# A change to a kernel

A Trainium2 kernel in raw Bass. Each change is traced through the code before it is run; then its result is given, and at the end why.

## The inputs

From the reference program:

~~~python
kernel_name = 'mk_seq_postln_d1_jaxref_r4_5e6651'
_drawn_inputs = setup_inputs
def setup_inputs(seed: int=0):
    np.random.seed(seed)
    _w = jnp.asarray
    def _L0_attn_setup():
        import math
        import jax, jax.numpy as jnp
        import numpy as np
        B, S, DIM, HEADS = (1, 512, 256, 16)
        HEAD_DIM = DIM // HEADS
        key = jax.random.key(seed)
        ks = jax.random.split(key, 6)
        scale = DIM ** (-0.5)
        x = jax.random.normal(ks[0], (B, S, DIM), jnp.float32)
        wq = jax.random.normal(ks[1], (DIM, DIM), jnp.float32) * scale
        wk = jax.random.normal(ks[2], (DIM, DIM), jnp.float32) * scale
        wv = jax.random.normal(ks[3], (DIM, DIM), jnp.float32) * scale
        wo = jax.random.normal(ks[4], (DIM, DIM), jnp.float32) * scale
        pope_bias = -jax.random.uniform(ks[5], (HEADS, HEAD_DIM), jnp.float32) * 3.0
        return {'x': x, 'wq': wq, 'wk': wk, 'wv': wv, 'wo': wo, 'pope_bias': pope_bias}
    _L0_attn_in = _L0_attn_setup()
    def _L0_ffn_setup():
        import math
        import jax, jax.numpy as jnp
        import numpy as np
        D_MODEL = 256
        D_HIDDEN = 1024
        N_EXPERTS = 8
        TOP_K = 2
        CAPACITY_FACTOR = 1.25
        key = jax.random.key(seed)
        ks = jax.random.split(key, 8)
        s = 0.02
        x = jax.random.normal(ks[0], (4, 512, D_MODEL), dtype=jnp.float32)
        router_w = jax.random.normal(ks[1], (D_MODEL, N_EXPERTS), dtype=jnp.float32) * s
        router_b = jnp.zeros((N_EXPERTS,), dtype=jnp.float32)
        w1 = jax.random.normal(ks[2], (N_EXPERTS, D_MODEL, D_HIDDEN), dtype=jnp.float32) * s
        b1 = jnp.zeros((N_EXPERTS, D_HIDDEN), dtype=jnp.float32)
        w2 = jax.random.normal(ks[3], (N_EXPERTS, D_HIDDEN, D_MODEL), dtype=jnp.float32) * s
        b2 = jnp.zeros((N_EXPERTS, D_MODEL), dtype=jnp.float32)
        return {'x': x, 'router_w': router_w, 'router_b': router_b, 'w1': w1, 'b1': b1, 'w2': w2, 'b2': b2}
    _L0_ffn_in = _L0_ffn_setup()
    _d = {'L0_attn_x': _L0_attn_in['x'], 'L0_attn_wq': _L0_attn_in['wq'], 'L0_attn_wk': _L0_attn_in['wk'], 'L0_attn_wv': _L0_attn_in['wv'], 'L0_attn_wo': _L0_attn_in['wo'], 'L0_attn_pope_bias': _L0_attn_in['pope_bias'], 'L0_ffn_router_w': _L0_ffn_in['router_w'], 'L0_ffn_router_b': _L0_ffn_in['router_b'], 'L0_ffn_w1': _L0_ffn_in['w1'], 'L0_ffn_b1': _L0_ffn_in['b1'], 'L0_ffn_w2': _L0_ffn_in['w2'], 'L0_ffn_b2': _L0_ffn_in['b2']}
    _x0 = _d['L0_attn_x']
    _d['L0_attn_x'] = jax.random.normal(jax.random.fold_in(jax.random.key(seed), 1), (4, 1024, 256), dtype=_x0.dtype)
    del _x0
    return _d
def setup_inputs(seed=0):
    import zlib
    import numpy as np
    out = dict(_drawn_inputs(seed))
    spreads = {'L0_ffn_router_b': (0.0, 0.473), 'L0_ffn_b1': (0.0, 0.8), 'L0_ffn_b2': (0.0, 0.4)}
    factors = {}
    for name, (base, spread) in spreads.items():
        noise = np.random.default_rng([zlib.crc32(name.encode()), seed]).standard_normal(out[name].shape)
        drawn = base * np.exp(spread * noise) if base else spread * noise
        out[name] = jnp.asarray(drawn.astype(out[name].dtype))
    for name, factor in factors.items():
        out[name] = (out[name] * factor).astype(out[name].dtype)
    return out
~~~

## The kernel

This version passes the check below. Parts that the changes do not touch are left out, as marked.

~~~python
from contextlib import ExitStack
import concourse.bass as bass
from concourse import mybir
F32 = mybir.dt.float32
F32R = mybir.dt.float32r
BF16 = mybir.dt.bfloat16
I32 = mybir.dt.int32
ALU = mybir.AluOpType
ACT = mybir.ActivationFunctionType
AX = mybir.AxisListType
P = 128
BATCH, SEQ, DIM, HEADS = 4, 1024, 256, 16
HD = DIM // HEADS
EXPERTS, HIDDEN = 8, 1024
# ... lines 15 to 19 left out
KC = DIM // P
TB = SEQ // P
GH = 4
GROUPS = HEADS // GH
HALF = SEQ // 2
# ... lines 25 to 31 left out
HK = HIDDEN // P
CH = CAP // 2
GATES = DIM
TOKEN = DIM + EXPERTS
WIDE = TOKEN + 1
OOB = 2 * SLOTS
def misc_schedule():
# ... lines 39 to 51 left out
    for b in range(BATCH - 1):
        s0 = STEPS * GROUPS * b
        for i in range(4):
            put(s0 + (22, 30, 38, 46)[i], ("qk", 2 * b + 2, i))
            put(s0 + (54, 62, 70, 78)[i], ("qk", 2 * b + 3, i))
        for i in range(TB):
            put(s0 + (33, 34, 35, 41, 42, 43, 49, 50)[i], ("v", b + 1, i))
        for c, s in ((2 * b + 2, s0 + 56), (2 * b + 3, s0 + 84)):
            put(s, ("norms", c))
# ... lines 61 to 82 left out
def build(nc, x_d, xT_d, wq_d, wk_d, wv_d, wo_d, bias_d, wr_d, br_d, w1_d, b1_d, w2_d, b2_d,
          trig_d, ident_d, tri_d, blocks_d, rev_d, base_d, blank_d, number_d, wop_d, woz_d, tile_d, out):
# ... lines 85 to 92 left out
    split_d = nc.dram_tensor("split_scratch", (2, BATCH, 2, HEADS, 2 * HD, SEQ), F32).ap()
    disp_d = nc.dram_tensor("dispatched", (SLOTS, WIDE), F32).ap()
    sum_d = nc.dram_tensor("sum_scratch", (TOKENS + CAP, DIM), F32).ap()
    with ExitStack() as both:
        sb2 = lambda name, shape, dt=F32: both.enter_context(nc.sbuf_tensor(name, shape, dt))
        ident = sb2("ident", [P, P])
        area_k = sb2("area_k", [P, KC * 2 * SEQ])
        area_q = sb2("area_q", [P, 2, 2, SEQ], F32R)
        area_s = sb2("area_s", [P, 2 * 2 * 2 * HALF], F32R)
        areas = (area_k, area_q, area_s)
        attention(nc, jobs, soft_at, number, first, last, x_d, xT_d, wq_d, wk_d, wv_d, wo_d, bias_d, wr_d,
                  br_d, trig_d, ident_d, tri_d, blocks_d, rev_d, base_d, blank_d, number_d, wop_d, woz_d, w1_d,
                  w2_d, split_d, disp_d, sum_d, ident, areas)
# ... lines 106 to 113 left out
def attention(nc, jobs, soft_at, number, first, last, x_d, xT_d, wq_d, wk_d, wv_d, wo_d, bias_d, wr_d, br_d,
              trig_d, ident_d, tri_d, blocks_d, rev_d, base_d, blank_d, number_d, wop_d, woz_d, w1_d, w2_d,
              split_d, disp_d, sum_d, ident, areas):
    with ExitStack() as ctx:
        sb = lambda name, shape, dt=F32: ctx.enter_context(nc.sbuf_tensor(name, shape, dt))
        sem = lambda name: ctx.enter_context(nc.semaphore(name))
        area_k, area_q, area_s = areas
        qtrig = sb("qtrig", [P, 2, SEQ])[:]
        ktrig = area_k[:].rearrange("p (k t n) -> p k t n", k=KC, t=2)
        raw1, raw2, w1s, w2s = weight_views(areas)
        wqk = sb("wqk", [P, 2, KC, DIM])
        wv = sb("wv", [P, KC, TOKEN])
# ... lines 126 to 128 left out
        wr = sb("wr", [P, KC, EXPERTS])
# ... lines 130 to 133 left out
        square = sb("square", [P, 4, HALF], BF16)
# ... lines 135 to 138 left out
        ang = sb("ang", [P, 6, KC])
        xT = sb("xT", [P, KC, SEQ])[:]
        raws = [sb(f"raw{i}", [P, HALF]) for i in range(2)]
        softs = [sb(f"soft{i}", [P, HALF]) for i in range(2)]
        embs = [sb(f"emb{i}", [P, 2, HALF]) for i in range(2)]
        split = [area_s[:, 4 * HALF * i:4 * HALF * (i + 1)].rearrange("p (s t n) -> p s t n", s=2, t=2)
# ... lines 145 to 148 left out
        stacks = [area_q[:], sb("stacks1", [P, 2, 2, SEQ], F32R)[:]]
        qst, kst = [[stack[:, qk] for stack in stacks] for qk in range(2)]
        row_ones = sb("row_ones", [P, P], F32R)
        row_maxs = [sb(f"row_max{i}", [P, SEQ], F32R) for i in range(2)]
        val = [sb(f"val{i}", [P, TB, HEADS, HD + 1]) for i in range(2)]
        NPB, NSB = 4, 3
        prob = [sb(f"prob{i}", [P, 2 * HALF]) for i in range(NPB)]
        oraw = sb("oraw", [P, HALF])
        oden = sb("oden", [P, HALF])
        tri_f, blocks_f = oraw[:, 0:P], oraw[:, P:2 * P]
        onorm = sb("onorm", [P, HALF])
        aTs = [sb(f"aT{i}", [P, KC, SEQ]) for i in range(2)]
# ... lines 161 to 168 left out
        before = sb("before", [P, EXPERTS], BF16)
        scatter_idx = sb("scatter_idx", [P, 2, TB], I32)
        gmax = sb("gmax", [P, 2 * GH * TB])
        gneg = sb("gneg", [P, GH * TB])
        grow = sb("grow", [GH * TB, P], F32R)
        spsum = [ctx.enter_context(nc.psum_tensor(f"spsum{i}", [P, 2, HALF], F32)) for i in range(NSB)]
        opsum = ctx.enter_context(nc.psum_tensor("opsum", [P, HALF], F32))
        misc = ctx.enter_context(nc.psum_tensor("misc", [P, HALF], F32))
        s_bias, s_krow = sem("s_bias"), sem("s_krow")
        s_wv = sem("s_wv")
# ... lines 179 to 185 stand in the diff
        s_blank, s_w0, s_whi = sem("s_blank"), sem("s_w0"), sem("s_whi")
        s_chain = sem("s_chain")
        s_actchain = sem("s_actchain")
        s_angle, s_sin = sem("s_angle"), sem("s_sin")
# ... lines 190 to 196 stand in the diff
        s_fill = [sem(f"s_fill{i}") for i in range(2)]
        s_score, s_exp, s_pv = sem("s_score"), sem("s_exp"), sem("s_pv")
        s_ofree, s_norm, s_aT, s_last = sem("s_ofree"), sem("s_onorm"), sem("s_aT"), sem("s_last_tile")
        s_scaled, s_cross = sem("s_scaled"), [sem(f"s_cross{n}") for n in range(2)]
# ... lines 201 to 204 left out
        GEN = 2 * GH * TB
# ... lines 206 to 209 left out
        banks = [misc, *(b[:, n, :] for b in spsum for n in range(2))]
        def bank(job):
            n = number[job]
            if n < early:
                kind, _, i = (*job, 0)[:3]
                if (kind, i) == ("v", TB - 1):
                    return opsum
                return banks[{"qk": i, "v": (4, 5, 6, 0, 1, 4, 5)[i % 7], "norms": 2, "count": 3}[kind]]
            return banks[(n - late) % len(banks)] if n >= late else misc
        def last_bank(t):
            n = t - TB // 2
            return spsum[(2, 0)[n // 2]][:, n % 2, :]
        def jobs_at(s):
# ... lines 223 to 228 stand in the diff
            return softplus_at(s - 1)
        def sums_at(s, part):
            if s in [NSTEP - n * TB + (1, 1, 2)[part] for n in (1, 2)]:
                return s // TB - 1
            s -= (2, 3, 5)[part]
# ... lines 234 to 244 left out
            return None
        def filled(eng, grp):
            if grp == NG - 1:
                for n in range(2):
# ... lines 249 to 261 stand in the diff
            eng.wait_ge(s_hi, u + 1)
            eng.wait_ge(s_split, u + 1)
            for part in range(2):
                eng.dma_start(split_d[qk, b, part, 8 * ct:8 * ct + 8, :, HALF * half:HALF * (half + 1)]
                              .rearrange("h (d t) n -> (h d) t n", t=2),
                              split[u % 2][:, part].bitcast(F32)
                              ).then_inc(s_store[i] if c else s_first[i], 16)
        def write_x1(eng, u, done):
            b, t0, t1 = UNITS[u]
            eng.wait_ge(s_x1, rows_ready[u + 1])
            eng.dma_start(sum_d[b * SEQ + P * t0:b * SEQ + P * t1].rearrange("(t p) d -> p t d", p=P),
                          ress[b % 2][:, t0:t1, 0:DIM]).then_inc(done, 16)
        @block.sync
        def _(sp):
            sp.dma_start(ang[:, 0, :], bias_d).then_inc(s_bias, 16)
# ... lines 277 to 284 stand in the diff
            sp.dma_start(tri_f[:], tri_d).then_inc(s_const, 16)
            sp.dma_start(blocks_f[:], blocks_d).then_inc(s_const, 16)
            sp.dma_start(ident[:], ident_d).then_inc(s_const, 16)
            sp.dma_start(woT[:, :, 0:DIM], wo_d).then_inc(s_const, 16)
            sp.dma_start(br[:], br_d.to_broadcast((P, EXPERTS))).then_inc(s_const, 16)
            sp.dma_start(blank[:], blank_d).then_inc(s_blank, 16)
            sp.dma_start(rev[:].rearrange("p t e -> p (t e)"), rev_d).then_inc(s_const, 16)
# ... lines 292 to 306 stand in the diff
                    stored(sp, grp // 2, i)
                if grp >= 2:
                    sp.wait_ge(s_score, 2 * STEPS * (grp - 1))
                for qk in range(2):
                    for part in range(2):
                        sp.dma_start(stacks[par][:, qk, part].bitcast(F32),
                                     split_d[qk, b, part, h0:h0 + GH].rearrange("h r n -> (h r) n")
                                     ).then_inc(s_fill[par], 16)
                add_maxima(grp)
            def fill_crossed():
                grp, par = NG - 1, (NG - 1) % 2
                b, h0 = grp // GROUPS, GH * (grp % GROUPS)
                for i in range(4):
                    stored(sp, grp // 2, i)
                sp.wait_ge(s_score, 2 * STEPS * (grp - 1))
                for n in range(2):
                    cols = slice(HALF * n, HALF * (n + 1))
                    for qk in range(2):
                        for part in range(2):
                            sp.dma_start(stacks[par][:, qk, part, cols].bitcast(F32),
                                         split_d[qk, b, part, h0:h0 + GH, :, cols].rearrange("h r n -> (h r) n")
                                         ).then_inc(s_cross[n], 16)
                add_maxima(grp)
            def add_maxima(grp):
                sp.wait_ge(s_flag, grp // 2 + 1)
                flag = sp.value_load(flags[0:1, grp // 2:grp // 2 + 1], min_val=0, max_val=P)
                with sp.If(flag > 0):
                    sp.wait_ge(g_free, (GEN + 2) * (grp + 1))
                    for j in range(GH):
                        sp.dma_start(row_maxs[grp % 2][ROWS * j:ROWS * j + 1].bitcast(F32),
                                     grow[TB * j:TB * (j + 1)].bitcast(F32)).then_inc(g_row, 16)
                with sp.Else():
                    sp.sem_inc(g_row, 16 * GH)
            def gather_heads(blk):
# ... lines 341 to 343 left out
                if b >= 2 and blk % (2 * GROUPS) == 0:
                    sp.wait_ge(s_full, number["tile", b - 2, TB - 1] + 1)
                for j in range(GH):
# ... lines 347 to 356 stand in the diff
                b = grp // GROUPS
                if grp == NG - 2:
                    fill_crossed()
# ... lines 360 to 366 left out
                if grp % GROUPS == 0 and b < BATCH - 1:
                    sp.wait_ge(s_full, number["qk", 2 * b + 1, 3] + 1)
# ... lines 369 to 374 left out
                if grp == NG - 1:
                    sp.wait_ge(s_hi, NG * 2)
# ... lines 377 to 384 left out
        def _(pool):
            pool.memset(row_ones[:].bitcast(F32), 1.0).then_inc(s_krow, 1)
            for i in range(2):
                pool.memset(val[i][:, :, :, HD:HD + 1], 1.0)
# ... lines 389 to 393 left out
            def clear_slots():
                pool.wait_ge(s_blank, 16)
                pool.dma_start(disp_d.rearrange("(t p) d -> p t d", p=P),
                               blank[:].unsqueeze(1).to_broadcast((P, SLOTS // P, WIDE))
                               ).then_inc(s_zero, 16)
                pool.dma_start(sum_d[TOKENS:].rearrange("(t p) d -> p t d", p=P),
                               blank[:, 0:DIM].unsqueeze(1).to_broadcast((P, ST, DIM))
                               ).then_inc(s_zero, 16)
            def split_rest(c, i):
                u = 4 * c + i
                raw = raws[u % 2]
                pool.wait_ge(s_raw, u + 1)
                pool.wait_ge(s_full, number["norms", c - 1] + 1)
                pool.tensor_tensor(square[:, i], raw[:], raw[:], ALU.mult).then_inc(s_square, 1)
                pool.wait_ge(s_hi, u + 1)
                pool.tensor_tensor(split[u % 2][:, 1], embs[u % 2][:], split[u % 2][:, 0].bitcast(F32),
                                   ALU.subtract).then_inc(s_split, 1)
                store(pool, c, i)
# ... lines 412 to 433 left out
                        scatter_rows(u, t, k)
            def normalise(blk):
                if blk:
# ... lines 437 to 442 stand in the diff
                if s == 12:
                    clear_slots()
                if (blk := sums_at(s, 2)) is not None:
# ... lines 446 to 458 left out
        def _(act):
# ... lines 460 to 462 left out
                ins.then_inc(s_actchain, 1)
                act.wait_ge(s_actchain, done[0])
            act.wait_ge(s_angle, 1)
# ... lines 466 to 476 stand in the diff
                chained(act.activation(soft[:], soft[:], ACT.Exp, scale=-1.0 if u < 4 else 1.0))
                act.activation(soft[:], soft[:], ACT.Ln, bias=1.0).then_inc(s_soft, 1)
            def first_square(u):
                act.wait_ge(s_raw, u + 1)
                act.activation(square[:, u], raw_of(u)[:], ACT.Square).then_inc(s_square, 1)
            def first_values(i):
                act.wait_ge(s_full, number["v", 0, i] + 1)
                act.wait_ge(s_clear, 1)
                src = bank(("v", 0, i))
                act.copy(xlog[:, 0, i], src[:, DIM:TOKEN])
# ... lines 487 to 510 stand in the diff
                chained(act.activation(lnt[:, 1, t0:t1], lnt[:, 0, t0:t1], ACT.Ln))
                act.activation(lnt[:, 2, t0:t1], lnt[:, 1, t0:t1], ACT.Exp, scale=-0.5).then_inc(s_rstd, 1)
            def weight_halves():
                act.wait_ge(s_w0, 32)
                for i in range(4):
                    stored(act, NG // 2 - 1, i)
                act.copy(w1s[:, 0], raw1).then_inc(s_whi, 1)
                act.wait_ge(s_score, 2 * (NSTEP - TB))
                act.copy(w2s[:, 0], raw2).then_inc(s_whi, 1)
# ... lines 520 to 524 left out
            for s in range(last + 1):
                if s < NSTEP:
                    for u in (2 * s, 2 * s + 1):
# ... lines 528 to 530 left out
                        act.activation(prob[u % NPB][:], spsum[u % NSB][:].rearrange("p a n -> p (a n)"),
                                       ACT.Exp, scale=HD ** -0.5).then_inc(s_exp, 1)
                for u in softplus_at(s):
                    softplus(u)
# ... lines 535 to 549 left out
        def _(pe):
            def begin(job):
                n, kind, i = number[job], job[0], job[-1]
                if n >= late:
                    pe.wait_ge(s_free, max(n - len(banks) + 1, late))
# ... lines 555 to 560 left out
                elif kind in ("norms", "count"):
                    pe.wait_ge(s_free, 3 if kind == "norms" else 4)
# ... lines 563 to 567 left out
            def run(job):
                kind, c, i = (*job, 0)[:3]
                misc = bank(job)
                begin(job)
                if kind == "qk":
                    ct, qk, half = c % KC, i % 2, i // 2
                    pe.wait_ge(s_wqk[qk], 16)
                    x_loaded(c // KC, half)
                    for k in range(KC):
                        ins = pe.matmul(misc[:], wqk[:, qk, k, P * ct:P * (ct + 1)],
                                        xT[:, k, HALF * half:HALF * (half + 1)],
                                        start=k == 0, stop=k == KC - 1)
                elif kind == "v":
                    pe.wait_ge(s_wv, 16)
                    pe.wait_ge(s_centred, 1)
                    x_loaded(c, i // (TB // 2))
                    for k in range(KC):
                        ins = pe.matmul(misc[:, 0:TOKEN], xT[:, k, P * i:P * (i + 1)], wv[:, k, :],
                                        start=k == 0, stop=k == KC - 1)
                elif kind == "norms":
# ... lines 588 to 595 left out
                elif kind == "fold":
                    pe.wait_ge(s_wop, 32)
                    for k in range(KC + 1):
                        for d in range(KC):
                            ins = pe.matmul(misc[:, EXPERTS * k:EXPERTS * (k + 1)], wop[:, d, P * k:P * (k + 1)],
                                            wv[:, d, DIM:], start=d == 0, stop=d == KC - 1)
                elif kind == "tile":
                    b = UNITS[c][0]
                    pe.wait_ge(s_aT, 16 * GH * (2 * GROUPS * (b + 1) if b < BATCH - 1 else 2 * NG - 2))
# ... lines 605 to 607 left out
                elif kind == "place":
# ... lines 609 to 612 left out
                    for t in range(t0, t1 - 1):
                        pe.matmul(pos[:, t - t0 + 1:, :], ones[:],
                                  mask[:, t:t + 1, :].to_broadcast((P, t1 - 1 - t, EXPERTS)),
                                  start=False, stop=False)
                    ins = pe.matmul(pos, ones[:],
                                    before[:].unsqueeze(1).to_broadcast((P, t1 - t0, EXPERTS)),
                                    start=False, stop=True)
                ins.then_inc(s_full, 1)
            def group(grp, shifted):
# ... lines 622 to 626 left out
                    for g in groups:
                        row_maxima(g, s0)
                else:
                    for g in groups:
# ... lines 631 to 637 stand in the diff
                        filled(pe, 0)
                    if s == NSTEP - 3 * TB and not shifted:
                        pe.wait_ge(s_cross[0], 64)
                    if s == NSTEP - 3 * TB + TB // 2 and not shifted:
# ... lines 642 to 661 left out
            def row_maxima(grp, s0):
# ... lines 663 to 666 left out
                for j in range(GH):
                    rows = slice(ROWS * j, ROWS * (j + 1))
                    for t in range(TB):
                        for half in range(2):
# ... lines 671 to 673 left out
                            for i, (a, b) in enumerate(TERMS):
                                ins = pe.matmul(misc[:], qst[par][rows, a, P * t:P * (t + 1)],
                                                kst[par][rows, b, HALF * half:HALF * (half + 1)],
# ... lines 677 to 679 left out
                pe.transpose(misc[0:GH * TB, 0:P], gneg[:], ident[:]).then_inc(g_full, 1)
                pe.wait_ge(g_row, 16 * GH * (grp + 1))
                pe.wait_ge(s_krow, 1)
            def scores(s, shifted):
                (grp, qh), kt = ORDER[s // TB], s % TB
                par = grp % 2
                cols = slice(HALF * qh, HALF * (qh + 1))
                for i, (a, b) in enumerate(TERMS):
                    for j in range(GH):
                        rows, u = slice(ROWS * j, ROWS * (j + 1)), 2 * s + j // 2
                        if i == 0 and j % 2 == 0 and u >= NSB:
                            pe.wait_ge(s_exp, u - NSB + 1)
                        ins = pe.matmul(spsum[u % NSB][:, j % 2, :], kst[par][rows, a, P * kt:P * (kt + 1)],
                                        qst[par][rows, b, cols], start=i == 0,
# ... lines 694 to 696 left out
                if shifted:
                    for j in range(GH):
                        u = 2 * s + j // 2
                        ins = pe.matmul(spsum[u % NSB][:, j % 2, :], row_ones[ROWS * j:ROWS * j + 1],
                                        row_maxs[par][ROWS * j:ROWS * j + 1, cols], start=False, stop=True)
                        if j % 2 == 1:
                            ins.then_inc(s_score, 1)
            def values(s):
                (grp, _), kt = ORDER[s // TB], s % TB
                b, h0 = grp // GROUPS, GH * (grp % GROUPS)
# ... lines 707 to 711 left out
                for j in range(GH):
                    ins = pe.matmul(opsum[32 * j:32 * j + HD + 1, :], val[b % 2][:, kt, h0 + j, :],
                                    prob[(2 * s + j // 2) % NPB][:, HALF * (j % 2):HALF * (j % 2 + 1)],
                                    start=kt == 0, stop=kt == TB - 1)
                ins.then_inc(s_pv, 1)
            def last_tokens(t):
                tok = slice(P * t, P * (t + 1))
                pe.wait_ge(s_aT, 16 * GH * (2 * NG - 4))
# ... lines 720 to 722 left out
            def last_heads(t):
                if t > TB // 2:
                    last_tokens(t)
                pe.wait_ge(s_aT, 16 * GH * (2 * NG - 1))
                tok = slice(P * t, P * (t + 1))
                pe.matmul(last_bank(t)[:, 0:TOKEN], aTs[1][0:P // 2, 1, tok], woT[0:P // 2, 1, :],
                          start=False, stop=False)
            def last_group(t):
                n = t - TB // 2
                pe.wait_ge(s_norm, 2 * NG + n // 2)
                pe.matmul(last_bank(t)[:, 0:TOKEN], onorm[:, P * n:P * (n + 1)], woz[:], start=False, stop=True
# ... lines 734 to 745 stand in the diff
                            filled(pe, s // STEPS)
                        choose(s // STEPS)
                    continue
                if s == NSTEP:
# ... lines 750 to 770 left out
        def _(dve):
            links = [0]
            def link(ins):
                links[0] += 1
                ins.then_inc(s_chain, 1)
                dve.wait_ge(s_chain, links[0])
            counts = {}
            def tell(ins, s):
                counts[s.name] = counts.get(s.name, 0) + 1
                ins.then_inc(s, 1)
                dve.wait_ge(s, counts[s.name])
            dve.wait_ge(s_bias, 16)
            link(dve.tensor_scalar(ang[:, 1, :], ang[:, 0, :], -2 * PI, 0.0, ALU.max, ALU.min))
# ... lines 784 to 792 stand in the diff
            link(dve.tensor_scalar(ang[:, 4, :], ang[:, 4, :], -1.0, None, ALU.mult))
            def key_angles(ct, cols):
                cosb, sinb, nsinb = ang[:, 4, ct:ct + 1], ang[:, 5, ct:ct + 1], ang[:, 3, ct:ct + 1]
                for t, first_factor in ((0, nsinb), (1, sinb)):
                    link(dve.tensor_scalar(ktrig[:, ct, t, cols], qtrig[:, 1 - t, cols], first_factor, None,
                                           ALU.mult))
                    link(dve.scalar_tensor_tensor(ktrig[:, ct, t, cols], qtrig[:, t, cols], cosb,
# ... lines 800 to 806 stand in the diff
            def first_product(u):
                qk, half = u % 2, u // 2
                table = ktrig[:, 0] if qk else qtrig
# ... lines 810 to 851 stand in the diff
                u = 4 * c + i
                raw, soft = raws[u % 2], softs[u % 2]
                dve.wait_ge(s_soft, u + 1)
                tell(dve.scalar_tensor_tensor(raw[:], raw[:], 0.0, soft[:], ALU.max, ALU.add), s_raw)
                encode(c, i)
            def encode(c, i):
                ct, qk, half = c % KC, i % 2, i // 2
                u = 4 * c + i
                raw = raw_of(u)
                table, emb = qtrig if qk == 0 else ktrig[:, ct], embs[u % 2]
                if u >= 2:
                    dve.wait_ge(s_split, u - 1)
                link(dve.tensor_tensor(emb[:], raw[:].unsqueeze(1).to_broadcast((P, 2, HALF)),
                                       table[:, :, HALF * half:HALF * (half + 1)], ALU.mult))
            def round_high(u):
                if u >= 2:
                    v = u - 2
                    stored(dve, v // 4, v % 4)
                tell(dve.tensor_copy(split[u % 2][:, 0], embs[u % 2][:]), s_hi)
            def read_out(job):
                kind, c, i = (*job, 0)[:3]
                misc = bank(job)
                dve.wait_ge(s_full, number[job] + 1)
                if kind == "qk":
                    u = 4 * c + i
                    raw, soft = raws[u % 2], softs[u % 2]
                    if u >= 2:
                        dve.wait_ge(s_square, u - 1)
                    tell(dve.tensor_copy(raw[:], misc[:]), s_free)
                    tell(dve.scalar_tensor_tensor(soft[:], raw[:], -1.0, raw[:], ALU.mult, ALU.min), s_abs)
                elif kind == "v":
                    link(dve.tensor_copy(xlog[:, c % 2, i], misc[:, DIM:TOKEN]))
                    tell(dve.tensor_copy(val[c % 2][:, i, :, 0:HD],
                                         misc[:, 0:DIM].rearrange("p (h d) -> p h d", h=HEADS)), s_free)
                elif kind == "norms":
                    tell(dve.tensor_reduce(tops[:], misc[:], AX.X, ALU.max), s_top)
                    tell(dve.memset(pairs[:], 0.0), s_free)
                elif kind == "count":
                    tell(dve.tensor_copy(pairs[:], misc[0:1, 0:P]), s_free)
                    top, row = pairs[:, 0:P // 2], pairs[:, P // 2:]
                    link(dve.tensor_tensor(top, top, row, ALU.max))
                    link(dve.tensor_tensor(row[:, 0:P // 4], top[:, 0:P // 4], top[:, P // 4:], ALU.mult))
                    link(dve.tensor_reduce(row[:, P // 4:P // 4 + 1], row[:, 0:P // 4], AX.X, ALU.max))
                    tell(dve.tensor_scalar(flags[0:1, c:c + 1], row[:, P // 4:P // 4 + 1],
                                           BOUND ** 2 * HD, None, ALU.is_gt), s_flag)
                elif kind == "fold":
                    link(dve.tensor_copy(woz[:, DIM:], misc[:, KC * EXPERTS:(KC + 1) * EXPERTS]))
                    tell(dve.tensor_copy(woT[:, :, DIM:], misc[:, 0:KC * EXPERTS].rearrange(
                        "p (k e) -> p k e", k=KC)), s_free)
                elif kind == "tile":
                    b, t0, t1 = UNITS[c]
                    res = ress[b % 2]
                    if i == t0:
                        dve.wait_ge(s_res, 16 * (b + 1))
                    link(dve.tensor_tensor(rt[:, 2, i], misc[:, DIM:TOKEN], xlog[:, b % 2, i], ALU.add))
                    tell(dve.tensor_tensor(res[:, i, 0:DIM], misc[:, 0:DIM], res[:, i, 0:DIM], ALU.add), s_free)
                    link(dve.bn_stats(stats[:, i, :], res[:, i, 0:DIM]))
                    link(dve.bn_aggr(mv[:, i, :], stats[:, i, :]))
                    if i + 1 == t1:
                        tell(dve.tensor_scalar(lnt[:, 0, t0:t1], mv[:, t0:t1, 1], EPS, None, ALU.add), s_var)
                elif kind == "place":
                    _, t0, t1 = UNITS[c]
                    slots(c, misc[:, 0:(t1 - t0) * EXPERTS].rearrange("p (t e) -> p t e", e=EXPERTS))
            def wide(a, n):
                return a.unsqueeze(2).to_broadcast((P, n, EXPERTS))
            def logits(t0, t1):
                T, n = slice(t0, t1), t1 - t0
                link(dve.tensor_tensor(rt[:, 0, T], rt[:, 2, T], wide(lnt[:, 4, T], n), ALU.mult))
                link(dve.tensor_tensor(rt[:, 0, T], rt[:, 0, T],
                                       br[:].unsqueeze(1).to_broadcast((P, n, EXPERTS)), ALU.add))
                link(dve.tensor_reduce(rs[:, 0, T], rt[:, 0, T], AX.X, ALU.max))
                tell(dve.tensor_tensor(rt[:, 1, T], rt[:, 0, T], wide(rs[:, 0, T], n), ALU.subtract),
                     s_logit)
            def last_outputs():
# ... lines 926 to 928 left out
                link(dve.stream_shuffle(oden[:], opsum[:], [HD] * 32))
                dve.wait_ge(s_aT, 16 * GH * blk)
                for half in range(2):
                    cols = slice(HALF // 2 * half, HALF // 2 * (half + 1))
                    link(dve.reciprocal(oden[:, cols], oden[:, cols]))
                    tell(dve.tensor_tensor(onorm[:, cols], opsum[:, cols], oden[:, cols], ALU.mult), s_norm)
            def last_unit():
                u = len(UNITS) - 1
                b, t0, t1 = UNITS[u]
                T = slice(t0, t1)
                link(dve.tensor_copy(ress[b % 2][:, T, TOKEN], token_no[:, TB * b + t0:TB * b + t1]))
                for t in range(t0, t1):
# ... lines 941 to 943 left out
                    link(dve.tensor_tensor(rt[:, 2, t], last_bank(t)[:, DIM:TOKEN], xlog[:, b % 2, t], ALU.add))
                tell(dve.tensor_scalar(lnt[:, 0, T], mv[:, T, 1], EPS, None, ALU.add), s_var)
                dve.wait_ge(s_rstd, u + 1)
                newton(dve, link, lnt[:, :, T])
                tell(dve.scalar_tensor_tensor(rs[:, 7, T], mv[:, T, 0], -1.0, lnt[:, 4, T], ALU.mult, ALU.mult),
# ... lines 949 to 958 left out
            def norm_pair(u, i):
                t0, res = UNITS[u][1] + 2 * i, ress[UNITS[u][0] % 2]
                for t in (t0, t0 + 1):
                    ins = dve.tensor_scalar(res[:, t, 0:DIM], res[:, t, 0:DIM], mv[:, t, 0:1],
                                            lnt[:, 4, t:t + 1], ALU.subtract, ALU.mult)
                    if t == t0:
                        link(ins)
                tell(ins, s_x1)
            def top_two(u):
                b, t0, t1 = UNITS[u]
                T, n = slice(t0, t1), t1 - t0
                below = rt[:, 1, T]
                for k in range(2):
                    pick = rt[:, 4 + k, T]
                    if k == 0:
                        link(dve.scalar_tensor_tensor(rt[:, 7, T], below, 0.0, rev[:, T], ALU.is_equal, ALU.mult))
                    else:
                        link(dve.tensor_reduce(rs[:, 4, T], rt[:, 3, T], AX.X, ALU.max))
                        link(dve.tensor_tensor(rt[:, 7, T], rt[:, 3, T], wide(rs[:, 4, T], n), ALU.is_equal))
                        link(dve.tensor_tensor(rt[:, 7, T], rt[:, 7, T], rev[:, T], ALU.mult))
# ... lines 979 to 1016 left out
            def general_maxima(grp):
                dve.wait_ge(s_flag, grp // 2 + 1)
                flag = dve.value_load(flags[0:1, grp // 2:grp // 2 + 1], min_val=0, max_val=P)
                with dve.If(flag > 0):
# ... lines 1021 to 1028 left out
                    dve.tensor_copy(grow[:], misc[0:GH * TB, 0:P]).then_inc(g_free, 1)
# ... lines 1030 to 1075 left out
def experts(nc, w1_d, b1_d, w2_d, b2_d, tile_d, disp_d, sum_d, ident, areas, out):
    with ExitStack() as ctx:
        sb = lambda name, shape, dt=F32: ctx.enter_context(nc.sbuf_tensor(name, shape, dt))
        sem = lambda name: ctx.enter_context(nc.semaphore(name))
# ... lines 1080 to 1169 left out
        def _(pool):
            for e in range(EXPERTS):
# ... lines 1172 to 1174 left out
                for t in range(ST):
                    pool.wait_ge(s_eo, ST * e + t + 1)
                    pool.indirect_dma_start(
                        sum_d, bass.IndirectOffsetOnAxis(ap=add_idx[e % 2][:, t:t + 1], axis=0),
                        eo[e % 2][:, t, :], None, bounds_check=TOKENS + CAP - 1,
                        compute_op=ALU.add).then_inc(s_add, 16)
# ... lines 1181 to 1238 left out
        def _(act):
            def first_half(e):
# ... lines 1241 to 1243 left out
                act.copy(w1s[e % 2][:, 0], raw1).then_inc(s_w1hi, 1)
            def second_half(e):
# ... lines 1246 to 1248 left out
                act.copy(w2s[e % 2][:, 0], raw2).then_inc(s_w2hi, 1)
# ... lines 1250 to 1290 left out
        def _(dve):
            links = [0]
            def link(ins):
                links[0] += 1
                ins.then_inc(s_chain, 1)
                dve.wait_ge(s_chain, links[0])
            def turned(e, t):
# ... lines 1298 to 1305 left out
                dve.tensor_tensor(lo, src, hi.bitcast(F32), ALU.subtract).then_inc(s_turned, 1)
            def remainder(e, t):
                k = t % KC
                if t < KC:
                    dve.wait_ge(s_w1hi, e)
                    dve.tensor_tensor(w1s[e % 2][:, 1, k], raw1[:, k], w1s[e % 2][:, 0, k].bitcast(F32),
                                      ALU.subtract).then_inc(s_w1lo, 1)
                elif t < 2 * KC:
                    part = slice(HK // KC * k, HK // KC * (k + 1))
# ... lines 1315 to 1318 left out
            def index(e):
# ... lines 1320 to 1331 left out
                dve.tensor_tensor(add_idx[e % 2][:], extra[:], token, ALU.add).then_inc(s_index, 1)
# ... lines 1333 to 1335 left out
            for e in range(EXPERTS):
                for m in range(HK):
# ... lines 1338 to 1343 left out
                    dve.tensor_tensor(hids[:, 1, m], hraw[n % NH][:], hids[:, 0, m].bitcast(F32),
                                      ALU.subtract).then_inc(s_hid, 1)
# ... lines 1346 to 1372 left out
            def scale_and_shift(n):
# ... lines 1374 to 1376 left out
                dve.scalar_tensor_tensor(lnt[b][:, 5, t0:t1], mv[:, b, t0:t1, 0], -1.0,
                                         lnt[b][:, 4, t0:t1], ALU.mult, ALU.mult).then_inc(s_shift, 1)
# ... lines 1379 to 1433 left out
~~~

## The check

Each version is built for the chip and then run in the instruction-level simulator with its race detector on. The run must end, and the outputs must be finite and agree with the reference within bounds. A version can fail by a data race, a semaphore race, a deadlock, NaN or inf, wrong values, a read of memory that it has not written, or a refusal by the build. The simulator fills memory that was never written with NaN and refuses most reads of bytes that still belong to an earlier tile.

## Change 1, to the kernel above

~~~diff
--- before.py
+++ after.py
@@ -179,7 +179,7 @@
         s_wqk, s_trig, s_xfirst = [[sem(f"{n}{i}") for i in range(2)] for n in ("s_wqk", "s_trig", "s_xfirst")]
         s_vcopy = sem("s_vcopy")
         s_setup, s_clear, s_sums = sem("s_setup"), sem("s_clear"), sem("s_sums")
-        s_emb, s_late = sem("s_emb"), sem("s_late_angles")
+        s_emb = sem("s_emb")
         s_wr, s_mean, s_centred = sem("s_wr"), sem("s_mean"), sem("s_centred")
         s_raw, s_hi = sem("s_raw"), sem("s_hi")
         s_const, s_wop, s_xT, s_res, s_zero = sem("s_const"), sem("s_wop"), sem("s_xT"), sem("s_res"), sem("s_zero")
@@ -190,7 +190,7 @@
         s_full, s_free = sem("s_misc_full"), sem("s_misc_free")
         s_abs, s_soft = sem("s_abs"), sem("s_soft")
         s_split = sem("s_split")
-        s_half = sem("s_half")
+        s_direct = [sem(f"s_direct{i}") for i in range(4)]
         s_first = [sem(f"s_first{i}") for i in range(4)]
         s_store = [sem(f"s_store{i}") for i in range(4)]
         s_square, s_top, s_flag = sem("s_square"), sem("s_top"), sem("s_flag")
@@ -223,6 +223,8 @@
             return jobs.get(s, ())
         def raw_of(u):
             return (oden, onorm)[u - 2] if u in (2, 3) else raws[u % 2]
+        def soft_of(u):
+            return prob[u - 2][:, 0:HALF] if u in (2, 3) else softs[u % 2]
         def softplus_at(s):
             return [u for u in sorted(soft_at) if soft_at[u] == s]
         def splits_at(s):
@@ -249,13 +251,16 @@
                     eng.wait_ge(s_cross[n], 64)
                 return
             if grp == 0:
-                eng.wait_ge(s_half, 64)
-            eng.wait_ge(s_fill[grp % 2], 64 * (grp // 2 + 1))
+                for i in range(4):
+                    eng.wait_ge(s_direct[i], 64)
+                return
+            eng.wait_ge(s_fill[grp % 2], 64 * ((grp + 1) // 2))
         def stored(eng, c, i):
             if c:
                 eng.wait_ge(s_store[i], 32 * c)
             else:
                 eng.wait_ge(s_first[i], 32)
+                eng.wait_ge(s_direct[i], 64)
         def store(eng, c, i):
             b, ct, qk, half = c // KC, c % KC, i % 2, i // 2
             u = 4 * c + i
@@ -277,8 +282,8 @@
             sp.dma_start(wqk[:, 0], wq_d).then_inc(s_wqk[0], 16)
             sp.dma_start(xT[:, :, 0:HALF], xT_d[0][:, :, 0:HALF]).then_inc(s_xfirst[0], 16)
             sp.dma_start(wqk[:, 1], wk_d).then_inc(s_wqk[1], 16)
+            sp.dma_start(qtrig[:, :, 0:HALF], trig_d[:, :, 0:HALF]).then_inc(s_trig[0], 16)
             sp.dma_start(wr[:], wr_d).then_inc(s_wr, 16)
-            sp.dma_start(qtrig[:, :, 0:HALF], trig_d[:, :, 0:HALF]).then_inc(s_trig[0], 16)
             sp.dma_start(xT[:, :, HALF:], xT_d[0][:, :, HALF:]).then_inc(s_xfirst[1], 16)
             sp.dma_start(qtrig[:, :, HALF:], trig_d[:, :, HALF:]).then_inc(s_trig[1], 16)
             sp.dma_start(wv[:, :, 0:DIM], wv_d).then_inc(s_wv, 16)
@@ -292,15 +297,13 @@
             sp.dma_start(token_no[:], number_d).then_inc(s_const, 16)
             sp.dma_start(slot_base[:].rearrange("p t e -> p (t e)"), base_d).then_inc(s_const, 16)
             sp.dma_start(ress[0][:, :, 0:DIM], x_d[0]).then_inc(s_res, 16)
-            def fill_half(n):
-                for i in (2 * n, 2 * n + 1):
-                    stored(sp, 0, i)
-                cols = slice(HALF * n, HALF * (n + 1))
-                for qk in range(2):
-                    for part in range(2):
-                        sp.dma_start(stacks[0][:, qk, part, cols].bitcast(F32),
-                                     split_d[qk, 0, part, 0:GH, :, cols].rearrange("h r n -> (h r) n")
-                                     ).then_inc(s_fill[0] if n else s_half, 16)
+            def fill_direct(i):
+                qk, cols = i % 2, slice(HALF * (i // 2), HALF * (i // 2 + 1))
+                for part, ready in ((0, s_hi), (1, s_split)):
+                    sp.wait_ge(ready, i + 1)
+                    for t in range(2):
+                        sp.dma_start(stacks[0][t:P:2, qk, part, cols].bitcast(F32),
+                                     split[i % 2][0:GH * HD, part, t].bitcast(F32)).then_inc(s_direct[i], 16)
             def fill(grp):
                 b, h0, par = grp // GROUPS, GH * (grp % GROUPS), grp % 2
                 for i in range(4):
@@ -347,10 +350,8 @@
                     r = (g % 2) * GH * HD + HD * j
                     sp.dma_start(aTs[b % 2][r:r + HD, g // 2, HALF * qh:HALF * (qh + 1)],
                                  onorm[32 * j:32 * j + HD, :]).then_inc(s_aT, 16)
-            for n in range(2):
-                store(sp, 0, 2 * n)
-                store(sp, 0, 2 * n + 1)
-                fill_half(n)
+            for i in range(4):
+                fill_direct(i)
             add_maxima(0)
             fill(1)
             for grp in range(NG):
@@ -437,6 +438,8 @@
                     pool.wait_ge(s_aT, 16 * GH * blk)
                 pool.wait_ge(s_sums, 2 * blk + 2)
                 pool.tensor_tensor(onorm[:], oraw[:], oden[:], ALU.mult).then_inc(s_norm, 1)
+            for i in range(4):
+                store(pool, 0, i)
             for s in range(last + 1):
                 for u in splits_at(s):
                     split_rest(u // 4, u % 4)
@@ -466,11 +469,9 @@
             act.activation(ang[:, 3:5, :], ang[:, 1:3, :], ACT.Sin).then_inc(s_sin, 1)
             act.preload_act_table_set("natural_log_exp_and_others")
             def softplus(u):
-                soft = softs[u % 2]
+                soft = soft_of(u)
                 if u < 4:
                     act.wait_ge(s_full, number["qk", 0, u] + 1)
-                    if u >= 2:
-                        act.wait_ge(s_raw, u - 1)
                     chained(act.activation(soft[:], bank(("qk", 0, u))[:], ACT.Abs))
                 else:
                     act.wait_ge(s_abs, u - 3)
@@ -487,24 +488,18 @@
                 act.copy(val[0][:, i, :, 0:HD], src[:, 0:DIM].rearrange("p (h d) -> p h d", h=HEADS)
                          ).then_inc(s_vcopy, 1)
             def first_batch():
-                softplus(0)
-                softplus(1)
-                first_square(0)
-                softplus(2)
-                first_square(1)
-                softplus(3)
-                first_values(0)
-                first_values(1)
-                first_square(2)
-                first_square(3)
-                act.wait_ge(s_trig[1], 16)
-                for t in range(2):
-                    act.mul(ktrig[:, 0, t, HALF:], qtrig[:, 1 - t, HALF:], ang[:, (3, 5)[t], 0:1]).then_inc(s_late, 1)
+                for u in range(4):
+                    softplus(u)
                 act.wait_ge(s_emb, 1)
+                act.copy(split[0][:, 0], embs[0][:]).then_inc(s_hi, 1)
+                for u in range(4):
+                    first_square(u)
+                for i in range(TB):
+                    first_values(i)
+                act.wait_ge(s_emb, 3)
                 stored(act, 0, 0)
+                act.wait_ge(s_hi, 2)
                 act.copy(split[0][:, 0], embs[0][:]).then_inc(s_hi, 1)
-                for i in range(2, TB):
-                    first_values(i)
             def rstd_guess(u):
                 _, t0, t1 = UNITS[u]
                 act.wait_ge(s_var, u + 1)
@@ -631,7 +626,8 @@
                         pe.sem_inc(g_full, GEN + 1)
                 if grp == 0 and not shifted:
                     idle_products(pe, banks[3][:, 0:P], ident, 5)
-                    pe.wait_ge(s_half, 64)
+                    pe.wait_ge(s_direct[0], 64)
+                    pe.wait_ge(s_direct[1], 64)
                     pe.wait_ge(s_vcopy, TB)
                 for s in range(s0, s0 + STEPS * len(groups)):
                     if s == TB // 2 and not shifted:
@@ -734,12 +730,15 @@
                           ).then_inc(s_last, 1)
             pe.wait_ge(s_krow, 1)
             idle_products(pe, spsum[2][:, 1, 0:P], row_ones[:].bitcast(F32), 13)
-            pe.wait_ge(s_wr, 16)
-            for k in range(KC):
-                ins = pe.matmul(opsum[:, 0:EXPERTS], row_ones[:].bitcast(F32), wr[:, k, :],
-                                start=k == 0, stop=k == KC - 1)
-            ins.then_inc(s_mean, 1)
+            def column_means():
+                pe.wait_ge(s_wr, 16)
+                for k in range(KC):
+                    ins = pe.matmul(banks[6][:, 0:EXPERTS], row_ones[:].bitcast(F32), wr[:, k, :],
+                                    start=k == 0, stop=k == KC - 1)
+                ins.then_inc(s_mean, 1)
             for s in range(first, last + 1):
+                if s == -6:
+                    column_means()
                 if 0 <= s < NSTEP:
                     if s % STEPS == 0 and s < NSTEP - STEPS:
                         if s:
@@ -784,9 +783,6 @@
             link(dve.tensor_scalar(ang[:, 1, :], ang[:, 1, :], PI, None, ALU.add))
             link(dve.scalar_tensor_tensor(ang[:, 2, :], ang[:, 1, :], -1.0, ang[:, 1, :], ALU.mult, ALU.min))
             tell(dve.tensor_scalar(ang[:, 2, :], ang[:, 2, :], PI / 2, None, ALU.add), s_angle)
-            dve.wait_ge(s_mean, 1)
-            tell(dve.scalar_tensor_tensor(wv[:, :, DIM:], opsum[:, 0:EXPERTS].unsqueeze(1).to_broadcast(
-                (P, KC, EXPERTS)), -1.0 / DIM, wr[:], ALU.mult, ALU.add), s_centred)
             link(dve.memset(opsum[:], 0.0))
             dve.wait_ge(s_sin, 1)
             link(dve.tensor_scalar(ang[:, 5, :], ang[:, 3, :], -1.0, None, ALU.mult))
@@ -800,7 +796,7 @@
                                                   ktrig[:, ct, t, cols], ALU.mult, ALU.add))
             def first_raw(u):
                 dve.wait_ge(s_soft, u + 1)
-                tell(dve.scalar_tensor_tensor(raw_of(u)[:], bank(("qk", 0, u))[:], 0.0, softs[u % 2][:],
+                tell(dve.scalar_tensor_tensor(raw_of(u)[:], bank(("qk", 0, u))[:], 0.0, soft_of(u)[:],
                                               ALU.max, ALU.add), s_raw)
                 dve.sem_inc(s_free, 1)
                 counts[s_free.name] = counts.get(s_free.name, 0) + 1
@@ -810,42 +806,41 @@
                 tell(dve.tensor_tensor(embs[u % 2][:], raw_of(u)[:].unsqueeze(1).to_broadcast((P, 2, HALF)),
                                        table[:, :, HALF * half:HALF * (half + 1)], ALU.mult), s_emb)
             def first_rest(u):
-                if u == 2:
-                    dve.wait_ge(s_hi, 3)
-                    counts[s_hi.name] = 3
+                if u in (0, 2):
+                    dve.wait_ge(s_hi, u + 1)
+                    counts[s_hi.name] = u + 1
                 else:
-                    stored(dve, 0, 1)
+                    if u == 3:
+                        stored(dve, 0, 1)
                     tell(dve.tensor_copy(split[u % 2][:, 0], embs[u % 2][:]), s_hi)
                 tell(dve.tensor_tensor(split[u % 2][:, 1], embs[u % 2][:], split[u % 2][:, 0].bitcast(F32),
                                        ALU.subtract), s_split)
-            def late_angles(t):
-                dve.wait_ge(s_late, t + 1)
-                link(dve.scalar_tensor_tensor(ktrig[:, 0, t, HALF:], qtrig[:, t, HALF:], ang[:, 4, 0:1],
-                                              ktrig[:, 0, t, HALF:], ALU.mult, ALU.add))
-            def first_split(u):
-                encode(0, u)
-                round_high(u)
-                tell(dve.tensor_tensor(split[u % 2][:, 1], embs[u % 2][:], split[u % 2][:, 0].bitcast(F32),
-                                       ALU.subtract), s_split)
+            def centre():
+                dve.wait_ge(s_mean, 1)
+                tell(dve.scalar_tensor_tensor(wv[:, :, DIM:], banks[6][:, 0:EXPERTS].unsqueeze(1).to_broadcast(
+                    (P, KC, EXPERTS)), -1.0 / DIM, wr[:], ALU.mult, ALU.add), s_centred)
             def first_batch():
                 dve.wait_ge(s_trig[0], 16)
                 key_angles(0, slice(0, HALF))
-                for u in (0, 1):
-                    first_raw(u)
-                    first_split(u)
-                for u in (2, 3):
-                    first_raw(u)
+                first_raw(0)
+                first_product(0)
+                centre()
+                first_raw(1)
+                first_product(1)
+                first_raw(2)
+                first_raw(3)
+                first_rest(0)
+                first_rest(1)
+                read_out(("norms", 0))
                 dve.wait_ge(s_trig[1], 16)
                 first_product(2)
-                read_out(("norms", 0))
-                late_angles(0)
                 read_out(("count", 0))
-                first_rest(2)
-                late_angles(1)
+                key_angles(0, slice(HALF, SEQ))
                 dve.wait_ge(s_vcopy, TB)
                 dve.sem_inc(s_free, TB)
                 counts[s_free.name] += TB
                 first_product(3)
+                first_rest(2)
                 first_rest(3)
                 dve.wait_ge(s_setup, 1)
             def split_unit(c, i):
~~~

### Trace

1. Hunks in order.
 - Semaphores: `s_late` and `s_half` go; four `s_direct` arrive.
 - `soft_of`: u = 2, 3 use `prob[0]`, `prob[1]` columns 0:HALF.
 - `filled` and `stored`: group 0 waits on `s_direct`; `s_fill` targets become `64 * ((grp + 1) // 2)`.
 - Loads: `wr` and the first `qtrig` half swap.
 - `fill_half` becomes `fill_direct`, SBUF to SBUF into `stacks[0]`.
 - The SP prologue drops the stores; Pool issues `store(pool, 0, i)` before its loop.
 - ACT: `softplus` loses its `s_raw` wait; `first_batch` is reordered.
 - PE: group 0 waits on `s_direct[0]` and `[1]`; the column means go to `banks[6]` at `s == -6`.
 - DVE: the centring moves into `centre()`; `first_rest` covers u = 0..3; `key_angles` replaces `late_angles`.

2. Layout of `fill_direct`. The DRAM route writes `"h (d t) n -> (h d) t n"`, so source row 16h+d with t lands in stack row 32h+2d+t. The direct route sends source row r = 16h+d to `stacks[0][t:P:2]`, row 2r+t = 32h+2d+t. These are equal. For i = 0..3, qk = i % 2 and the half is i // 2; t = 0 fills the 64 even rows and t = 1 the 64 odd rows. With two parts, every byte of `stacks[0]` is written. Dim 0 steps two partitions. The Trainium skill says that a DMA takes its partition from dim 0, and here only dim 0 steps partitions; the one-row step limit is stated for compute engines. Both sides are [64, 512] in F32, so nothing is cast on the SP queue.

3. Counts of `s_direct` and `s_fill`. Each `s_direct[i]` receives 2 parts x 2 t x 16 = 64, and every printed wait asks for 64, the full count. `s_fill[0]` is now raised only by groups 2, 4, ..., 14: group 2 waits (3)//2 = 1 x 64 and group 14 waits 7 x 64, with seven fills by then. `s_fill[1]`: group 1 waits 64 and group 13 waits 7 x 64. Group 15 uses `s_cross`. The counts agree.

4. Can `s_hi` be met by the wrong increment? ACT raises it to 1 after `s_emb` 1. DVE `first_rest(0)` waits for 1 and sets its count to 1, and `first_rest(1)` raises it to 2. ACT's second copy stands behind `act.wait_ge(s_hi, 2)` and makes 3. `first_rest(2)` waits for 3, and `first_rest(3)` makes 4. Each increment follows the one before it by a wait. `s_split` and `s_emb` are raised by DVE alone, 1 to 4, through `tell`.

5. Reuse of `split[0]` and `split[1]`. Does u = 2 overwrite bytes that the DMAs of u = 0 still read? ACT runs `stored(act, 0, 0)`, which waits for `s_first[0]` at 32 and `s_direct[0]` at 64, so both readers are finished. The low part in `first_rest(2)` comes after `s_hi` 3, which follows those waits. DVE's read of the high part for u = 0 ended before `s_split` 1, on which the DMAs depended. For u = 3, `stored(dve, 0, 1)` stands before the copy. For u = 4, `round_high` asks for `stored(dve, 0, 2)`, which now includes `s_direct[2]`. The reuse is ordered.

6. Reuse of `embs`. `first_product(2)` rewrites `embs[0]`. ACT's read ended at `s_hi` 1, awaited in `first_rest(0)`, and DVE's own subtract was awaited by `tell`. `first_product(3)` rewrites `embs[1]` after `first_rest(1)` has ended. ACT reads the second contents after `s_emb` 3, which is u = 2.

7. `soft_of` and the removed `s_raw` wait. That wait protected `softs[0]` and `softs[1]` for u = 2, 3; those units now write `prob[0]` and `prob[1]`. Abs writes each slice before Exp and Ln read it, through `chained`. Could ACT's first attention Exp overwrite `prob[0]` while `first_raw(2)` reads it? The Exp consumes scores that PE issues after `s_direct[1]` reaches 64. That needs `s_split` 2 from `first_rest(1)`, after `first_raw(2)` and `first_raw(3)` were awaited. This closes. For u = 4, `softs[0]` is written by DVE in `read_out`, after its own awaited read.

8. The means in `banks[6]`, which is `spsum[2][:, 1, :]`. The earlier idle products write that bank too, but on PE, and PSUM writes land in issue order there. `centre` reads it after `s_mean`. The next printed user is v job 2, and every v job waits for `s_centred`. `wr` reaches DVE through PE's `s_wr` wait. The `opsum` memset precedes `s_centred`, so v job 7 in `opsum` follows it.

9. Does PE reach `s == -6` in time? The steps of the first jobs are left out. DVE stops in `centre` until `s_mean`; the four qk jobs need only loads and separate banks 0..3, so they may come either side. Were a v, norms or count job placed before step -6, PE would block; the printed lines do not show such a placement. This remains an exposure, not a finding.

10. Cycle search in the prologue. ACT runs four softplus units, needing only qk outputs, then `s_emb` 1 (DVE, after `s_soft` 1), then squares needing `s_raw` 4. DVE gives `s_raw` 2 to 4 after `centre`, then waits for `s_hi` 1, already supplied before the squares. `read_out(("norms", 0))` needs PE's norms over the squares. ACT's eight `first_values` need v jobs and `s_clear`, not any later DVE result except through PE's order; the count job needs the norms result that DVE delivers before waiting for `s_vcopy`. ACT's `s_emb` 3 comes from `first_product(2)`, before DVE's `s_vcopy` wait. SP's `fill_direct(2)` waits for `s_hi` 3, which needs `s_first[0]` from Pool and `s_direct[0]`, both already issuable. No cycle appears in these lines.

11. Pool's early stores. `store(pool, 0, i)` waits for `s_hi` and `s_split` at i+1, reaching 4 and 4. DVE's `first_rest(3)` needs only `s_first[1]` from Pool, issued earlier. The Pool memsets stand ahead; the lines that raise `s_clear` and `s_setup` are left out. `fill(1)` reads the DRAM scratch after `stored(sp, 0, i)`, 32 per unit.

12. Keys' second half. `key_angles(0, slice(HALF, SEQ))` runs after `s_trig[1]` on DVE, and `first_product(3)` is the first reader of `ktrig[:, 0]` there. `first_product(2)` uses `qtrig` only. Both multiplications link, so the missing ACT work needs no semaphore.

13. Group 0 on PE. Steps 0..3 use keys 0:512 and queries 0:512, units 0 and 1, covered by the two waits. At `s == TB // 2` = 4, `filled(pe, 0)` waits for all four. `fill(2)` overwrites `stacks[0]` only after `s_score` reaches 2 * STEPS.

14. Counts on `s_free`: `first_raw` gives 4, norms 5, count 6, then eight for v, 14 in all, in the order that existed before. Norms waits for 3, so bank 2 is free of both readers; count waits for 4, so bank 3 is free too.

15. Weighing. No fault follows from the printed lines. The riskiest new access is the direct DMA's read of `split[0]` against ACT's rewrite for u = 2, closed by `eng.wait_ge(s_direct[i], 64)` in `stored`. What is left is the placement of step -6 against unseen job steps. The forecast is a pass.

Verdict before the run: it passes the check (chance of passing: 82 in 100).

### Result

The version passed the check. It also gave the right result on a Trainium2 chip.

## Why change 1 passed

A near version failed with a data race:

~~~text
RaceCondition: Single-core race (core 0)
READ(emb0) without proper synchronization with prior op WRITE(emb0) which is DVE instruction #24, but this READ is only synchronized with DVE instructions through #20.
Prior Instruction I-19634 : DVE TensorTensor wait:S[s_trig1]>=16 out=[dt.float32@emb0_set:[[1024, 128], [1, 1024]]] in=[dt.float32@oden_set:[[512, 128], [0, 2], [1, 512]], dt.float32@qtrig_set+512:[[2048, 128], [1024, 2], [1, 512]]] op=AluOpType.mult  update:S[s_emb]++1
Current Instruction I-1450 : ACT TensorCopy wait:S[s_hi]>=2 out=[dt.float32r@area_s_set:[[4096, 128], [1, 1024]]] in=[dt.float32@emb0_set:[[1024, 128], [1, 1024]]]  update:S[s_hi]++1
~~~

From that version to this one:

~~~diff
--- before.py
+++ after.py
@@ -497,5 +497,5 @@
                 for i in range(TB):
                     first_values(i)
-                act.wait_ge(s_emb, 2)
+                act.wait_ge(s_emb, 3)
                 stored(act, 0, 0)
                 act.wait_ge(s_hi, 2)
~~~

The easiest break is the second `act.copy(split[0][:, 0], embs[0][:])`, which needs unit 2's product. In the new DVE order `first_product(0)`, `(1)`, `(2)` raise `s_emb` to 1, 2 and 3. So `act.wait_ge(s_emb, 3)` is the wait that names the write of unit 2.

No other wait there does. `s_hi` reaches 2 in `first_rest(1)`, before `read_out(("norms", 0))` and `first_product(2)`. `stored(act, 0, 0)` concerns only unit 0's DMAs.

The near version had `act.wait_ge(s_emb, 2)`, met by `first_product(1)`, which wrote `embs[1]`. Its message names that pair: DVE #24, the TensorTensor into `emb0` waiting on `s_trig1`, against I-1450, the ACT copy waiting for `s_hi` of 2. "Through #20" fits the `s_hi` copy of `first_rest(1)`: the subtract, the reduce and the memset are likely 21 to 23, then the product is 24.

Before the change, `act.wait_ge(s_emb, 1)` sufficed, because units 0 and 1 went through `encode` and unit 2 gave the first `s_emb`.

The rule comes from the code and the message: a wait orders a read after the producer whose increment lifts the counter to its target, and not after what that engine writes later.

The trace in hindsight. The forecast was right. Step 6 decided it: "ACT reads the second contents after `s_emb` 3, which is u = 2" is the ordering that the near version lacked. Step 15 ranked the rewrite of `split[0]` as riskier; that rewrite is closed by `stored`.



Step 9 rested on left-out job steps, and step 11 left the source of `s_clear` and `s_setup` open. The passing run settles both: PE reaches `column_means()` before any job that needs it, and the Pool prologue does not block.

To carry over. When a reorder adds earlier increments to a semaphore shared by several units, recount which unit's write lifts it to each wait's target, and do not rely on a neighbouring wait whose increment is issued before that write.
